# A change to a kernel

A Trainium2 kernel in raw Bass. Each change is traced through the code before it is run; then its result is given, and at the end why.

## The inputs

The reference program's inputs, by name, type and shape:

~~~text
x: float32 [16, 128, 128]
fside_Bx1x1024x16_0: float32 [16, 1, 128, 16]
cond_1024: float32 [16, 128]
L0_cond_W: float32 [128, 128]
L0_cond_fc_bias: float32 [128]
L0_ffn_W1: float32 [512, 128]
L0_ffn_b1: float32 [512]
L0_ffn_W2: float32 [128, 512]
L0_ffn_b2: float32 [128]
L1_cond_Wxz: float32 [128, 128]
L1_cond_bxz: float32 [128]
L1_cond_Whz: float32 [128, 128]
L1_cond_bhz: float32 [128]
L1_cond_Wxr: float32 [128, 128]
L1_cond_bxr: float32 [128]
L1_cond_Whr: float32 [128, 128]
L1_cond_bhr: float32 [128]
L1_cond_Wxh: float32 [128, 128]
L1_cond_bxh: float32 [128]
L1_cond_Whh: float32 [128, 128]
L1_cond_bhh: float32 [128]
L1_cond_Whq: float32 [128, 128]
L1_cond_bhq: float32 [128]
L1_ffn_router_w: float32 [32, 128]
L1_ffn_router_b: float32 [32]
L1_ffn_weights1: float32 [32, 128, 32]
L1_ffn_bias1: float32 [32, 32]
L1_ffn_weights2: float32 [32, 32, 128]
L1_ffn_bias2: float32 [32, 128]
~~~

## The kernel

This version passes the check below. Parts that the changes do not touch are left out, as marked.

~~~python
from contextlib import ExitStack
import numpy as np
import concourse.bass as bass
from concourse import mybir
F32 = mybir.dt.float32
BF16 = mybir.dt.bfloat16
F16 = mybir.dt.float16
U32 = mybir.dt.uint32
ALU = mybir.AluOpType
ACT = mybir.ActivationFunctionType
AX = mybir.AxisListType
B, T, C = 16, 128, 128
R = 16
FF = 4 * C
NF = FF // C
E, HE = 32, 32
NE = E * HE // 128
STEPS = 16
K = T // STEPS
N = STEPS * B
EPS = 1e-5
EXPERT_STEPS = dict(logits=2, best=3, choice=4, penalties=5, turn=6, hidden=7)
LAST_STEPS = dict(logits=2, best=2, choice=3, penalties=3, turn=4, hidden=5)
PRE_GROUPS = [range(0, 4), range(4, 8), range(8, 12), range(12, 14), range(14, 16)]
LOW_RANK_SCALE = 1.0 / (C * R)
KEEP_WARM = 6
OFF = 1e30
V_FC, V_COND, V_B1, V_B2, V_BHQ, V_E1 = 0, 1, 1 + B, 1 + B + NF, 2 + B + NF, 3 + B + NF
NV = V_E1 + NE
WXR, WXZ, WXH, WHR, WHZ, WHH, WHQ = range(7)
GATES = 3
def cols(k, n=N):
    return slice(k * n, (k + 1) * n) if isinstance(k, int) else bass.ds(k * n, n)
def build(nc, xT, vT, early, vectors, ffn, gru, gate_bias, consts, expand, router,
          w1, w2, bias1, bias2, outT):
    ctx = ExitStack()
    with ctx:
        def sb(name, shape, dt=F32):
            return ctx.enter_context(nc.sbuf_tensor(name, shape, dt))
        def bank(name):
            return ctx.enter_context(nc.psum_tensor(name, [128, 512], F32))
        def sem(name):
            return ctx.enter_context(nc.semaphore(name))
# ... lines 44 to 48 left out
        gru_sb = sb("gru_sb", [128, 7, C])
# ... lines 50 to 70 left out
        wq16 = sb("wq16", [128, 2, FF], F16)
# ... lines 72 to 77 left out
        gru_hi = sb("gru_hi", [128, WHQ, C], F16)
        gru_lo = sb("gru_lo", [128, WHQ, C], F16)
# ... lines 80 to 96 left out
        hid = sb("hid", [128, 2, N])
        hid_hi = sb("hid_hi", [128, 4, N], F16)
        hid_lo = sb("hid_lo", [128, 4, N], F16)
        hist = sb("hist", [128, 2, N])
        y_sb = sb("y_sb", [128, N])
        y_hi = sb("y_hi", [128, N], F16)
        y_lo = sb("y_lo", [128, N], F16)
        lg = sb("lg", [128, 2, E])
        top = sb("top", [128, 2, 8])
# ... lines 106 to 110 left out
        y_last = sb("y_last", [128, 2, 128])
        y_last_hi = sb("y_last_hi", [128, 2, 128], F16)
        y_last_lo = sb("y_last_lo", [128, 2, 128], F16)
        lg_last = sb("lg_last", [128, 2, E])
        top_last = sb("top_last", [128, 2, 8])
        idx_last = sb("idx_last", [128, 2, 8], U32)
        pen_last = sb("pen_last", [128, 2, 96], BF16)
        penT_last = sb("penT_last", [E + 3, 2, 128], BF16)
        maskT_last = sb("maskT_last", [96, 2, 128], BF16)
        hid_last_hi = sb("hid_last_hi", [128, 2, NE, 128], F16)
        hid_last_lo = sb("hid_last_lo", [128, 2, NE, 128], F16)
        r_sb = sb("r_sb", [128, 2, B])
        z_sb = sb("z_sb", [128, 2, B])
        cand = sb("cand", [128, 2, B])
        keep = sb("keep", [128, 2, B])
        rh = sb("rh", [128, 2, B])
        zh = sb("zh", [128, 2, B])
        m = sb("m", [128, 2, B])
        rh_p = sb("rh_p", [128, 2, 2, B], F16)
        zh_p = sb("zh_p", [128, 2, 2, B], F16)
        m_p = sb("m_p", [128, 2, 2, B], F16)
        R_bank = [bank("R0"), bank("R1")]
        ZH_bank = [bank("ZH0"), bank("ZH1")]
        F_bank = [bank("F0"), bank("F1")]
        O_bank = bank("O")
        L_bank = bank("L")
        vv_bank = [F_bank[0], F_bank[1], R_bank[0], R_bank[1]]
        pre_bank = [ZH_bank[0], ZH_bank[1], O_bank, L_bank, R_bank[0]]
        maskT_ps = L_bank[:, 320:320 + N // 2].bitcast(BF16)
        last_hid_bank = [R_bank[0], ZH_bank[0], F_bank[0], F_bank[1]]
        last_out_bank = [R_bank[1], ZH_bank[1]]
        x_in = [sem(f"x_in{i}") for i in range(4)]
        v_first_in = sem("v_first_in")
        v_in, early_in, vec_in, ffn_in, gru_in = (sem(n) for n in
            ("v_in", "early_in", "vec_in", "ffn_in", "gru_in"))
        gb_in, const_in, expand_in, router_in, w1_in, w2_in, b2_in = (sem(n) for n in
            ("gb_in", "const_in", "expand_in", "router_in", "w1_in", "w2_in", "b2_in"))
        ones_set = sem("ones_set")
        vv_mm, weff_made, pre_mm, pre_made, g_made = (sem(n) for n in
            ("vv_mm", "weff_made", "pre_mm", "pre_made", "g_made"))
        bias_made, asum_made, gamma_mm, thr_step, below_made, wq_made = (sem(n) for n in
            ("bias_made", "asum_made", "gamma_mm", "thr_step", "below_made", "wq_made"))
        gb_step, b2_step, ident_made, expand_made = (sem(n) for n in
            ("gb_step", "b2_step", "ident_made", "expand_made"))
        ffn_hid_mm, ffn_relu, ffn_out_mm, x1_made = (sem(n) for n in
            ("ffn_hid_mm", "ffn_relu", "ffn_out_mm", "x1_made"))
        proj_mm = sem("proj_mm")
        whq_mm, y2_made, logit_mm, logits_made, top_made, idx_made, pen_made = (sem(n) for n in
            ("whq_mm", "y2_made", "logit_mm", "logits_made", "top_made", "idx_made", "pen_made"))
        turn_mm, masks_made, exp_hid_mm, exp_relu, exp_out_mm, res_made, out_sent = (sem(n) for n in
            ("turn_mm", "masks_made", "exp_hid_mm", "exp_relu", "exp_out_mm", "res_made", "out_sent"))
        r_mm, z_mm, cand_mm = sem("r_mm"), sem("z_mm"), sem("cand_mm")
        r_made, z_made, cand_made = sem("r_made"), sem("z_made"), sem("cand_made")
        keep_made, h_made = sem("keep_made"), sem("h_made")
        rh_full, zh_full, m_full = sem("rh_full"), sem("zh_full"), sem("m_full")
        rh_hi, zh_hi, m_hi = sem("rh_hi"), sem("zh_hi"), sem("m_hi")
        rh_lo, zh_lo, m_lo = sem("rh_lo"), sem("zh_lo"), sem("m_lo")
        gru_hi_made, gru_lo_made = sem("gru_hi_made"), sem("gru_lo_made")
        wq16_made, ffn0_out = sem("wq16_made"), sem("ffn0_out")
        w1_hi_made, w2_hi_made, router_hi_made, w_lo_made = (sem(n) for n in
            ("w1_hi_made", "w2_hi_made", "router_hi_made", "w_lo_made"))
        g_hi_made, g_lo_made, x1_hi_made, x1_lo_made = (sem(n) for n in
            ("g_hi_made", "g_lo_made", "x1_hi_made", "x1_lo_made"))
        ffn_hi, ffn_lo, exp_hi, exp_lo, y_hi_made, y_lo_made = (sem(n) for n in
            ("ffn_hi", "ffn_lo", "exp_hi", "exp_lo", "y_hi_made", "y_lo_made"))
        b1_in, b1_step, b1_rows, b1_ones = (sem(n) for n in ("b1_in", "b1_step", "b1_rows", "b1_ones"))
        last_y_mm, last_y, last_y_hi, last_y_lo, last_logit_mm, last_logits, last_top, last_idx = (
            sem("last_" + n) for n in ("y_mm", "y", "y_hi", "y_lo", "logit_mm", "logits", "top", "idx"))
        last_pen, last_turn_mm, last_masks, last_hid_mm, last_hi, last_lo, last_out_mm, last_res, last_sent = (
            sem("last_" + n) for n in ("pen", "turn_mm", "masks", "hid_mm", "hi", "lo", "out_mm", "res", "sent"))
        block = ctx.enter_context(nc.Block())
        def hist_col(par, t):
            if t < 0:
                par, t = 1 - par, STEPS - 1
            return hist[:, par, t * B:(t + 1) * B]
        @block.sync
        def _(sp):
# ... lines 188 to 195 left out
            def store(f, par):
                sp.wait_ge(res_made, f + 1)
                sp.dma_start(outT[:, cols(f)], res[:, par, :]).then_inc(out_sent, 16)
                sp.wait_ge(out_sent, 16 * f + 48)
# ... lines 200 to 211 left out
        def _(pool):
# ... lines 213 to 216 left out
            def g_low(n):
                pool.wait_ge(g_hi_made, n)
                nc.gpsimd.tensor_tensor(g_lo[:, cols(n)], g[:, cols(n)], g_hi[:, cols(n)],
                                        ALU.subtract).then_inc(g_lo_made, 1)
            def x1_low(n):
                pool.wait_ge(x1_hi_made, n)
                nc.gpsimd.tensor_tensor(x1_lo[:], x1[:, cols(n)], x1_hi[:], ALU.subtract).then_inc(x1_lo_made, 1)
            def ffn_low(n, j):
                pool.wait_ge(ffn_hi, (n - 1) * NF + j + 1)
                nc.gpsimd.tensor_tensor(hid_lo[:, j, :], hid[:, j % 2, :], hid_hi[:, j, :],
                                        ALU.subtract).then_inc(ffn_lo, 1)
            def expert_low(q, c):
                pool.wait_ge(exp_hi, q * NE + c + 1)
                nc.gpsimd.tensor_tensor(hid_lo[:, c % 4, :], hid[:, c % 2, :], hid_hi[:, c % 4, :],
                                        ALU.subtract).then_inc(exp_lo, 1)
            pool.wait_ge(gb_in, 16)
            pool.wait_ge(const_in, 16)
# ... lines 234 to 239 left out
            pool.wait_ge(gb_step, 2)
            t_t(gres[:, 0, :], gsum[:], gpart[:, 0, :], ALU.subtract).then_inc(gb_step, 1)
            pool.wait_ge(gb_step, 3)
            t_s(gpart[:, 1, :], gres[:, 0, :], 0.0, None, ALU.add).then_inc(gb_step, 1)
            pool.wait_ge(gb_step, 4)
            t_t(gres[:, 1, :], gres[:, 0, :], gpart[:, 1, :], ALU.subtract).then_inc(gb_step, 1)
            t_s(gpick[:, 0, :], gpart[:, 0, :], pick[0:3, 0:1], None, ALU.mult).then_inc(gb_step, 1)
            t_s(gpick[:, 1, :], gpart[:, 1, :], pick[0:3, 1:2], None, ALU.mult).then_inc(gb_step, 1)
            pool.wait_ge(gb_step, 7)
            t_s(gpick[:, 2, :], gres[:, 1, :], pick[0:3, 2:3], None, ALU.mult).then_inc(gb_step, 1)
            t_t(gpick[:, 3, :], gpick[:, 0, :], gpick[:, 1, :], ALU.add).then_inc(gb_step, 1)
            pool.wait_ge(gb_step, 9)
            t_t(gbias3[:], gpick[:, 2, :], gpick[:, 3, :], ALU.add).then_inc(gb_step, 1)
            g_low(1)
            def chunk(k, first, experts, ffn, more_g):
                if ffn:
                    for j in range(NF):
# ... lines 257 to 260 left out
                if first:
                    for hi_made, full, hi, lo in ((w1_hi_made, w1_sb[:], w1_hi[:], w1_lo[:]),
                                                  (w2_hi_made, w2_sb[:], w2_hi[:], w2_lo[:]),
                                                  (router_hi_made, router_sb[:, 0, :], router_hi[:], router_lo[:])):
                        pool.wait_ge(hi_made, 1 if hi_made is router_hi_made else 2)
                        nc.gpsimd.tensor_tensor(lo, full, hi, ALU.subtract).then_inc(w_lo_made, 1)
                if experts:
                    for c in range(NE):
# ... lines 269 to 279 left out
        def _(act):
            act.dma_start(wt_sb[:], early).then_inc(early_in, 16)
            act.dma_start(vec[:], vectors).then_inc(vec_in, 16)
            act.dma_start(ffn_sb[:], ffn).then_inc(ffn_in, 16)
            act.dma_start(gru_sb[:], gru).then_inc(gru_in, 16)
            act.dma_start(expand_sb[:], expand).then_inc(expand_in, 16)
            act.dma_start(w1_sb[:], w1).then_inc(w1_in, 16)
            def ffn_hidden_relu(n, j):
                act.wait_ge(ffn_hid_mm, n * NF + j + 1)
                if j >= 2:
                    if isinstance(n, int) and n == 0:
                        act.wait_ge(ffn0_out, j - 1)
                    else:
                        act.wait_ge(ffn_lo, (n - 1) * NF + j - 1)
                nc.scalar.activation(hid[:, j % 2, :], F_bank[j % 2][:, 0:N], ACT.Relu,
                                     bias=vec[:, V_B1 + j:V_B1 + j + 1]).then_inc(ffn_relu, 1)
            def ffn_hidden_high(n, j):
                nc.scalar.activation(hid_hi[:, j, :], F_bank[j % 2][:, 0:N], ACT.Relu,
                                     bias=vec[:, V_B1 + j:V_B1 + j + 1]).then_inc(ffn_hi, 1)
            def y_evacuate(q):
                act.wait_ge(whq_mm, q + 1)
                nc.scalar.activation(y_sb[:], L_bank[:, 0:N], ACT.Identity,
                                     bias=vec[:, V_BHQ:V_BHQ + 1]).then_inc(y2_made, 1)
            def expert_relu(q, c):
                act.wait_ge(exp_hid_mm, q * NE + c + 1)
                if c >= 2:
                    act.wait_ge(exp_lo, q * NE + c - 1)
                nc.scalar.activation(hid[:, c % 2, :], F_bank[c % 2][:, 0:N], ACT.Relu,
                                     bias=vec[:, V_E1 + c:V_E1 + c + 1]).then_inc(exp_relu, 1)
            def last_y_evacuate(h):
                act.wait_ge(last_y_mm, h + 1)
                nc.scalar.activation(y_last[:, h, :], L_bank[:, 0:128], ACT.Identity,
                                     bias=vec[:, V_BHQ:V_BHQ + 1]).then_inc(last_y, 1)
            def last_relu(h, c):
                act.wait_ge(last_hid_mm, h * NE + c + 2)
                nc.scalar.activation(hid_last_hi[:, h, c:c + 2, :],
                                     last_hid_bank[c // 2][:, 0:256].rearrange("p (c n) -> p c n", c=2),
                                     ACT.Relu).then_inc(last_hi, 1)
# ... lines 318 to 321 left out
            for j in range(NF):
                ffn_hidden_relu(0, j)
            def gru_chunk(k, par, experts, ffn, last=False):
                at = LAST_STEPS if last else EXPERT_STEPS
                for t in range(STEPS):
                    p = t % 2
                    act.wait_ge(r_mm, k * STEPS + t + 1)
                    nc.scalar.activation(r_sb[:, p, :], R_bank[par][:, t * B:(t + 1) * B],
                                         ACT.Sigmoid).then_inc(r_made, 1)
                    act.wait_ge(z_mm, k * STEPS + t + 1)
                    nc.scalar.activation(z_sb[:, p, :], ZH_bank[par][:, t * B:(t + 1) * B],
                                         ACT.Sigmoid).then_inc(z_made, 1)
                    if experts and t == 1:
                        y_evacuate(k - 1)
                    if last and t == 9:
                        last_y_evacuate(0)
                    act.wait_ge(cand_mm, k * STEPS + t + 1)
                    nc.scalar.activation(cand[:, p, :], ZH_bank[par][:, N + t * B:N + (t + 1) * B],
                                         ACT.Tanh).then_inc(cand_made, 1)
                    if ffn and t < NF:
                        ffn_hidden_relu(k + 1, t)
                        ffn_hidden_high(k + 1, t)
                    if experts and at["hidden"] <= t < at["hidden"] + NE:
                        expert_relu(k - 1, t - at["hidden"])
                    if last and 13 <= t:
                        last_relu(0, 2 * (t - 13))
# ... lines 348 to 359 left out
        def _(dve):
# ... lines 361 to 371 left out
            def logits(q):
                dve.wait_ge(logit_mm, q + 1)
                nc.vector.tensor_tensor(
                    lg[:], L_bank[:, N:N + 2 * E].rearrange("p (i e) -> p i e", i=2),
                    router_sb[:, 1:2, :].broadcast_to([128, 2, E]), ALU.add).then_inc(logits_made, 1)
            def best_logit(q):
                for i in range(2):
                    nc.vector.max(top[:, i, :], lg[:, i, :]).then_inc(top_made, 1)
            def best_expert(q):
                for i in range(2):
                    nc.vector.max_index(idx[:, i, :], top[:, i, :], lg[:, i, :]).then_inc(idx_made, 1)
            def penalties(q):
                dve.wait_ge(idx_made, 2 * q + 2)
                for i in range(2):
                    nc.vector.tensor_scalar(pen[:, i, :], const_sb[:, 128:224], idx[:, i, 0:1], 1.0,
                                            ALU.is_equal, ALU.subtract).then_inc(pen_made, 1)
            def masks(q):
                dve.wait_ge(turn_mm, q + 1)
                nc.vector.tensor_copy(penT[:], maskT_ps[0:E, :]).then_inc(masks_made, 1)
                nc.vector.tensor_scalar(maskT[:], maskT_ps[0:96, :], 1.0, None, ALU.add).then_inc(masks_made, 1)
            def finish(f, par):
                dve.wait_ge(exp_out_mm, f * NE + NE)
                dve.wait_ge(out_sent, 16 * f + 16)
                nc.vector.scalar_tensor_tensor(out=res[:, par, :], in0=O_bank[:, 0:N], scalar=0.0,
                                               in1=x1[:, cols(f)], op0=ALU.max,
                                               op1=ALU.add).then_inc(res_made, 1)
            def g_high(n):
                nc.vector.tensor_scalar(g_hi[:, cols(n)], g[:, cols(n)], 1.0, None, ALU.mult).then_inc(g_hi_made, 1)
            def x1_high(n):
                dve.wait_ge(x1_made, n + 1)
                nc.vector.tensor_scalar(x1_hi[:], x1[:, cols(n)], 1.0, None, ALU.mult).then_inc(x1_hi_made, 1)
            def y_high(q):
                dve.wait_ge(y2_made, q + 1)
                nc.vector.tensor_copy(y_hi[:], y_sb[:]).then_inc(y_hi_made, 1)
            def y_low(q):
                dve.wait_ge(y_hi_made, q + 1)
                nc.vector.tensor_tensor(y_lo[:], y_sb[:], y_hi[:], ALU.subtract).then_inc(y_lo_made, 1)
            def expert_high(q, c):
                dve.wait_ge(exp_relu, q * NE + c + 1)
                if c >= 4:
                    dve.wait_ge(exp_out_mm, q * NE + c - 3)
                nc.vector.tensor_copy(hid_hi[:, c % 4, :], hid[:, c % 2, :]).then_inc(exp_hi, 1)
            def last_y_high(h):
                dve.wait_ge(last_y, h + 1)
                nc.vector.tensor_copy(y_last_hi[:, h, :], y_last[:, h, :]).then_inc(last_y_hi, 1)
            def last_y_low(h):
                dve.wait_ge(last_y_hi, h + 1)
                nc.vector.tensor_tensor(y_last_lo[:, h, :], y_last[:, h, :], y_last_hi[:, h, :],
                                        ALU.subtract).then_inc(last_y_lo, 1)
            def last_best_logit(h):
                dve.wait_ge(last_logit_mm, h + 1)
                nc.vector.tensor_tensor(lg_last[:, h, :], L_bank[:, N:N + E], router_sb[:, 1, :],
                                        ALU.add).then_inc(last_logits, 1)
                dve.wait_ge(last_logits, h + 1)
                nc.vector.max(top_last[:, h, :], lg_last[:, h, :]).then_inc(last_top, 1)
            def last_best_expert(h):
                dve.wait_ge(last_top, h + 1)
                nc.vector.max_index(idx_last[:, h, :], top_last[:, h, :], lg_last[:, h, :]).then_inc(last_idx, 1)
            def last_penalties(h):
                dve.wait_ge(last_idx, h + 1)
                nc.vector.tensor_scalar(pen_last[:, h, :], const_sb[:, 128:224], idx_last[:, h, 0:1], 1.0,
                                        ALU.is_equal, ALU.subtract).then_inc(last_pen, 1)
            def make_last_masks(h):
                dve.wait_ge(last_turn_mm, h + 1)
                nc.vector.tensor_copy(penT_last[0:E, h, :], maskT_ps[0:E, 0:128]).then_inc(last_masks, 1)
                nc.vector.tensor_scalar(maskT_last[:, h, :], maskT_ps[0:96, 0:128], 1.0, None,
                                        ALU.add).then_inc(last_masks, 1)
            def last_low(h, c):
                dve.wait_ge(last_hi, (h * NE + c) // 2 + 1)
                nc.vector.scalar_tensor_tensor(
                    out=hid_last_lo[:, h, c:c + 2, :],
                    in0=last_hid_bank[c // 2][:, 0:256].rearrange("p (c n) -> p c n", c=2), scalar=0.0,
                    in1=hid_last_hi[:, h, c:c + 2, :], op0=ALU.max, op1=ALU.subtract).then_inc(last_lo, 1)
            def last_finish(h):
                dve.wait_ge(last_out_mm, h + 1)
                if h == 0:
                    dve.wait_ge(out_sent, K * 16)
                half = slice(h * 128, (h + 1) * 128)
                nc.vector.scalar_tensor_tensor(
                    out=res[:, (K - 1) % 2, half], in0=last_out_bank[h][:, 0:128], scalar=0.0,
                    in1=x1[:, (K - 1) * N + h * 128:(K - 1) * N + (h + 1) * 128],
                    op0=ALU.max, op1=ALU.add).then_inc(last_res, 1)
            nc.vector.memset(res[:], 0.0).then_inc(out_sent, 32)
            dve.wait_ge(vec_in, 16)
            nc.vector.tensor_scalar(seq_bias[:], vec[:, V_COND:V_COND + B], vec[:, V_FC:V_FC + 1], None,
                                    ALU.add).then_inc(bias_made, 1)
            h0 = vec[:, V_COND:V_COND + B]
            nc.vector.tensor_copy(hist[:, 1, (STEPS - 1) * B:N], h0).then_inc(h_made, 1)
            nc.vector.tensor_copy(m_p[:, 0, 0, :], h0).then_inc(m_hi, 1)
            dve.wait_ge(m_hi, 1)
            nc.vector.tensor_tensor(m_p[:, 0, 1, :], h0, m_p[:, 0, 0, :], ALU.subtract).then_inc(m_lo, 1)
            def effective_weights(i):
                dve.wait_ge(vv_mm, i + 1)
                nc.vector.scalar_tensor_tensor(
                    out=weff[:, 4 * i:4 * i + 4, :],
                    in0=vv_bank[i][:].rearrange("p (b c) -> p b c", b=4), scalar=LOW_RANK_SCALE,
                    in1=wt_sb[:].rearrange("p (o c) -> p o c", o=1).broadcast_to([128, 4, C]),
                    op0=ALU.mult, op1=ALU.add).then_inc(weff_made, 1)
            def pre_activations(i):
                dve.wait_ge(pre_mm, i + 1)
                if i >= 3:
                    dve.wait_ge(g_made, i - 2)
                seqs, n = PRE_GROUPS[i], len(PRE_GROUPS[i])
                nc.vector.tensor_tensor(
                    pre[:, i % 3, 0:n, :], pre_bank[i][:, 0:n * T].rearrange("p (b t) -> p b t", b=n),
                    seq_bias[:, seqs.start:seqs.stop].rearrange("p (b o) -> p b o", o=1).broadcast_to([128, n, T]),
                    ALU.add).then_inc(pre_made, 1)
            def below_threshold(w):
                nc.vector.tensor_scalar(below[:, w, :], ffn_sb[:, w, :], nthr[:, w:w + 1], None,
                                        ALU.is_lt).then_inc(below_made, 1)
            def ternary(w):
                dve.wait_ge(below_made, w + 1)
                nc.vector.scalar_tensor_tensor(out=wq[:, w, :], in0=ffn_sb[:, w, :], scalar=thr[:, w:w + 1],
                                               in1=below[:, w, :], op0=ALU.is_gt,
                                               op1=ALU.subtract).then_inc(wq_made, 1)
            dve.wait_ge(early_in, 16)
            effective_weights(0)
# ... lines 489 to 495 left out
            nc.vector.tensor_scalar(gam[:], F_bank[0][:, 0:2], 1.0 / (FF * C), EPS,
                                    ALU.mult, ALU.add).then_inc(thr_step, 1)
            dve.wait_ge(thr_step, 1)
            nc.vector.tensor_scalar(thr[:], gam[:], 0.5, None, ALU.mult).then_inc(thr_step, 1)
            nc.vector.tensor_scalar(nthr[:], gam[:], -0.5, None, ALU.mult).then_inc(thr_step, 1)
            dve.wait_ge(thr_step, 3)
            dve.wait_ge(bias_made, 1)
# ... lines 503 to 509 left out
            dve.wait_ge(wq_made, 2)
            nc.vector.tensor_copy(wq16[:], wq[:]).then_inc(wq16_made, 1)
            dve.wait_ge(gru_in, 16)
            nc.vector.tensor_copy(gru_hi[:], gru_sb[:, 0:WHQ, :]).then_inc(gru_hi_made, 1)
            dve.wait_ge(gru_hi_made, 1)
            nc.vector.tensor_tensor(gru_lo[:], gru_sb[:, 0:WHQ, :], gru_hi[:], ALU.subtract).then_inc(gru_lo_made, 1)
            dve.wait_ge(g_made, len(PRE_GROUPS))
            g_high(1)
            x1_evacuate(0)
            def router_constants(t):
                if t == 1:
                    nc.vector.tensor_copy(ident[:], const_sb[:, 0:128]).then_inc(ident_made, 1)
                if t in (2, 3):
                    dve.wait_ge(expand_in, 16)
                    half = slice((t - 2) * 512, (t - 1) * 512)
                    nc.vector.tensor_scalar(expand_off[0:E, half], expand_sb[:, half], OFF, None,
                                            ALU.mult).then_inc(expand_made, 1)
                if t in (5, 7):
                    dve.wait_ge(w1_in, 16)
# ... lines 529 to 540 left out
                if t == 7:
                    dve.wait_ge(b2_step, 1)
                    nc.vector.tensor_tensor(b2res[:, 0, :], b2_sb[:], b2part[:, 0, :], ALU.subtract).then_inc(b2_step, 1)
                if t == 10:
                    dve.wait_ge(b2_step, 2)
                    nc.vector.tensor_copy(b2part[:, 1, :], b2res[:, 0, :]).then_inc(b2_step, 1)
                if t == 11:
                    dve.wait_ge(b2_step, 3)
                    nc.vector.tensor_tensor(b2res[:, 1, :], b2res[:, 0, :], b2part[:, 1, :], ALU.subtract).then_inc(b2_step, 1)
                if t == 13:
                    dve.wait_ge(b2_step, 4)
# ... lines 552 to 557 left out
            def bias1_parts(quarter, i):
                at = cols(quarter)
                if i == 0:
                    dve.wait_ge(b1_in, 16)
                else:
                    dve.wait_ge(b1_step, 5 * quarter + i)
                parts, rest = b1part[:, :, at], b1res[:, :, at]
                if i == 0:
                    ins = nc.vector.tensor_copy(parts[:, 0, :], b1_sb[:, at])
                if i == 1:
                    ins = nc.vector.tensor_tensor(rest[:, 0, :], b1_sb[:, at], parts[:, 0, :], ALU.subtract)
                if i == 2:
                    ins = nc.vector.tensor_copy(parts[:, 1, :], rest[:, 0, :])
                if i == 3:
                    ins = nc.vector.tensor_tensor(rest[:, 1, :], rest[:, 0, :], parts[:, 1, :], ALU.subtract)
                if i == 4:
                    ins = nc.vector.tensor_copy(parts[:, 2, :], rest[:, 1, :])
                ins.then_inc(b1_step, 1)
            def gru_chunk(k, par, first, experts, ffn, fin, more_g, last=False):
                at = LAST_STEPS if last else EXPERT_STEPS
                for t in range(STEPS):
                    p, q = t % 2, (t + 1) % 2
                    h_old, h_new = hist_col(par, t - 1), hist_col(par, t)
                    step = k * STEPS + t
                    dve.wait_ge(h_made, step + 1)
                    dve.wait_ge(r_made, step + 1)
                    nc.vector.tensor_tensor(rh_p[:, p, 0, :], r_sb[:, p, :], h_old, ALU.mult).then_inc(rh_hi, 1)
                    nc.vector.tensor_tensor(rh[:, p, :], r_sb[:, p, :], h_old, ALU.mult).then_inc(rh_full, 1)
                    dve.wait_ge(rh_full, step + 1)
                    nc.vector.tensor_tensor(rh_p[:, p, 1, :], rh[:, p, :], rh_p[:, p, 0, :],
                                            ALU.subtract).then_inc(rh_lo, 1)
                    dve.wait_ge(z_made, step + 1)
                    nc.vector.tensor_tensor(zh_p[:, q, 0, :], z_sb[:, p, :], h_old, ALU.mult).then_inc(zh_hi, 1)
                    nc.vector.tensor_tensor(zh[:, q, :], z_sb[:, p, :], h_old, ALU.mult).then_inc(zh_full, 1)
                    if experts and t == at["choice"]:
                        dve.wait_ge(top_made, 2 * k)
                    nc.vector.tensor_scalar(keep[:, p, :], z_sb[:, p, :], -1.0, 1.0,
                                            ALU.mult, ALU.add).then_inc(keep_made, 1)
                    dve.wait_ge(zh_full, step + 1)
                    nc.vector.tensor_tensor(zh_p[:, q, 1, :], zh[:, q, :], zh_p[:, q, 0, :],
                                            ALU.subtract).then_inc(zh_lo, 1)
                    if experts and t == 1:
                        y_high(k - 1)
                    if experts and t == at["choice"]:
                        best_expert(k - 1)
                    if last and t == 9:
                        last_y_high(0)
                    if ffn and t == 5:
                        x1_high(k + 1)
                    dve.wait_ge(keep_made, step + 1)
                    dve.wait_ge(cand_made, step + 1)
                    nc.vector.tensor_tensor(m_p[:, q, 0, :], keep[:, p, :], cand[:, p, :], ALU.mult).then_inc(m_hi, 1)
                    nc.vector.tensor_tensor(m[:, q, :], keep[:, p, :], cand[:, p, :], ALU.mult).then_inc(m_full, 1)
                    dve.wait_ge(m_full, step + 1)
                    nc.vector.tensor_tensor(m_p[:, q, 1, :], m[:, q, :], m_p[:, q, 0, :],
                                            ALU.subtract).then_inc(m_lo, 1)
                    if experts and t == at["best"] and not last:
                        dve.wait_ge(logits_made, k)
                    nc.vector.tensor_tensor(h_new, zh[:, q, :], m[:, q, :], ALU.add).then_inc(h_made, 1)
                    if fin and t == 0:
                        finish(k - 2, par)
                    if experts and t == at["logits"]:
                        logits(k - 1)
                    if last and t == at["best"]:
                        dve.wait_ge(logits_made, k)
                    if ffn and t == 4:
                        x1_evacuate(k + 1)
                    if last and t == 12:
                        make_last_masks(0)
                    if experts:
                        if t == 1:
# ... lines 629 to 637 left out
                    if more_g and t == 9:
                        g_high(k + 2)
                    if first:
                        router_constants(t)
                    if fin and more_g and 10 <= t < 15:
                        bias1_parts(k - 2, t - 10)
                    if last and t == 9:
                        last_y_low(0)
                    if last and t == 10:
                        last_best_logit(0)
                    if last and t == 11:
# ... lines 649 to 674 left out
        def _(pe):
            mm = nc.tensor.matmul
            def three(out, w_hi, w_lo, a_hi, a_lo, stop, wait_lo=None, start=False):
                mm(out, w_lo, a_hi, start=start, stop=False)
                mm(out, w_hi, a_hi, start=False, stop=False)
                if wait_lo:
                    pe.wait_ge(*wait_lo)
                return mm(out, w_hi, a_lo, start=False, stop=stop)
            def ffn_hidden(n, j):
                if j >= 2:
                    pe.wait_ge(ffn_relu, n * NF + j - 1)
                w = wq16[:, 0, j * 128:(j + 1) * 128]
                mm(F_bank[j % 2][:, 0:N], w, g_hi[:, cols(n)], start=True, stop=False)
                mm(F_bank[j % 2][:, 0:N], w, g_lo[:, cols(n)], start=False, stop=True).then_inc(ffn_hid_mm, 1)
            def ffn_out(n, j):
                w = wq16[:, 1, j * 128:(j + 1) * 128]
                pe.wait_ge(ffn_hi, (n - 1) * NF + j + 1)
                mm(O_bank[:, 0:N], w, hid_hi[:, j, :], start=(j == 0), stop=False)
                pe.wait_ge(ffn_lo, (n - 1) * NF + j + 1)
                i = mm(O_bank[:, 0:N], w, hid_lo[:, j, :], start=False, stop=(j == NF - 1))
                if j == NF - 1:
                    i.then_inc(ffn_out_mm, 1)
            def projection(par, gate):
                return [R_bank[par][:, 0:N], ZH_bank[par][:, 0:N], ZH_bank[par][:, N:2 * N]][gate]
            def project_bias(par, gate):
                mm(projection(par, gate), gbias3[:, gate * C:(gate + 1) * C], ones3[:], start=(gate < 2), stop=False,
                   skip_group_check=True)
            def project_first(gate):
                mm(projection(0, gate), gru_sb[:, WXR + gate, :], x1[:, cols(0)], start=False, stop=False,
                   skip_group_check=True)
            def project_high(n, par, gate):
                if gate == 0:
                    pe.wait_ge(x1_hi_made, n)
                mm(projection(par, gate), gru_lo[:, WXR + gate, :], x1_hi[:], start=False, stop=False,
                   skip_group_check=True)
                mm(projection(par, gate), gru_hi[:, WXR + gate, :], x1_hi[:], start=False, stop=False,
                   skip_group_check=True)
            def project_low(n, par, gate):
                if gate == 0:
                    pe.wait_ge(x1_lo_made, n)
                mm(projection(par, gate), gru_hi[:, WXR + gate, :], x1_lo[:], start=False, stop=False,
                   skip_group_check=True)
            def whq(q, par, half):
                at = slice(half * (N // 2), (half + 1) * (N // 2))
                i = mm(L_bank[:, at], gru_sb[:, WHQ, :], hist[:, par, at], start=True, stop=True)
                if half == 1:
                    i.then_inc(whq_mm, 1)
            def router_logits(q):
                pe.wait_ge(y_lo_made, q + 1)
                for i in range(2):
                    out, tok = L_bank[:, N + i * E:N + (i + 1) * E], slice(i * 128, (i + 1) * 128)
                    mm(out, y_lo[:, tok], router_hi[:], start=True, stop=False)
                    mm(out, y_hi[:, tok], router_hi[:], start=False, stop=False)
                    ins = mm(out, y_hi[:, tok], router_lo[:], start=False, stop=True)
                ins.then_inc(logit_mm, 1)
            def turn_masks(q):
                pe.wait_ge(pen_made, 2 * q + 2)
                for i in range(2):
                    ins = nc.tensor.transpose(maskT_ps[0:96, i * 128:(i + 1) * 128], pen[:, i, :], ident[:])
                ins.then_inc(turn_mm, 1)
# ... lines 735 to 743 left out
            def expert_bias2(q):
                pe.wait_ge(masks_made, 2 * q + 2)
                mm(O_bank[:, 0:N], bias2_3[:], maskT[:], start=True, stop=False)
            def expert_out(q, c):
                pe.wait_ge(exp_hi, q * NE + c + 1)
                three(O_bank[:, 0:N], w2_hi[:, c, :], w2_lo[:, c, :], hid_hi[:, c % 4, :], hid_lo[:, c % 4, :],
                      c == NE - 1, (exp_lo, q * NE + c + 1)).then_inc(exp_out_mm, 1)
            def last_whq(h):
                mm(L_bank[:, 0:128], gru_sb[:, WHQ, :], hist[:, (K - 1) % 2, h * 128:(h + 1) * 128],
                   start=True, stop=True).then_inc(last_y_mm, 1)
            def last_router_logits(h):
                pe.wait_ge(last_y_lo, h + 1)
                out = L_bank[:, N:N + E]
                mm(out, y_last_lo[:, h, :], router_hi[:], start=True, stop=False)
                mm(out, y_last_hi[:, h, :], router_hi[:], start=False, stop=False)
                mm(out, y_last_hi[:, h, :], router_lo[:], start=False, stop=True).then_inc(last_logit_mm, 1)
            def last_turn_masks(h):
                pe.wait_ge(last_pen, h + 1)
                nc.tensor.transpose(maskT_ps[0:96, 0:128], pen_last[:, h, :], ident[:]).then_inc(last_turn_mm, 1)
            def last_hidden(h, c):
                if h == 1 and c % 2 == 0:
                    pe.wait_ge(last_lo, c // 2 + 1)
                out = last_hid_bank[c // 2][:, (c % 2) * 128:(c % 2 + 1) * 128]
                block_c = slice(c * 128, (c + 1) * 128)
                three(out, w1_hi[:, block_c], w1_lo[:, block_c], y_last_hi[:, h, :], y_last_lo[:, h, :],
                      False, start=True)
                if c == 0:
                    pe.wait_ge(last_masks, 2 * h + 2)
                mm(out, expand_off[:, block_c], penT_last[:, h, :], start=False, stop=True).then_inc(last_hid_mm, 1)
            def last_out(h, c):
                out = last_out_bank[h][:, 0:128]
                if c == 0:
                    mm(out, bias2_3[:], maskT_last[:, h, :], start=True, stop=False)
                if c % 2 == 0:
                    pe.wait_ge(last_lo, (h * NE + c) // 2 + 1)
                ins = three(out, w2_hi[:, c, :], w2_lo[:, c, :], hid_last_hi[:, h, c, :],
                            hid_last_lo[:, h, c, :], c == NE - 1)
                if c == NE - 1:
                    ins.then_inc(last_out_mm, 1)
            def product(out, gate, part, low=False):
                if not low:
                    mm(out, gru_lo[:, WHR + gate, :], part, start=False, stop=False, skip_group_check=True)
                return mm(out, gru_hi[:, WHR + gate, :], part, start=False, stop=low, skip_group_check=True)
            def low_rank(i):
                for b in range(4 * i, 4 * i + 4):
                    ins = mm(vv_bank[i][:, (b % 4) * C:(b % 4 + 1) * C], v_sb[:, b, :], v_sb[:, b, :],
                             start=True, stop=True)
                ins.then_inc(vv_mm, 1)
            def pre_product(i):
                seqs = PRE_GROUPS[i]
                pe.wait_ge(weff_made, seqs.start // 4 + 1)
                pe.wait_ge(x_in[seqs.start // 4], 16)
                for j, b in enumerate(seqs):
                    ins = mm(pre_bank[i][:, j * T:(j + 1) * T], weff[:, b, :], x_sb[:, b, :],
                             start=True, stop=True)
                ins.then_inc(pre_mm, 1)
# ... lines 800 to 805 left out
            pe.wait_ge(ones_set, 2)
            mm(F_bank[0][:, 0:2], ones[:], asum[:], start=True, stop=True).then_inc(gamma_mm, 1)
            for i in range(len(PRE_GROUPS)):
                pre_product(i)
            pe.wait_ge(below_made, 1)
            for _ in range(KEEP_WARM):
                mm(F_bank[1][:], below[:, 0, 0:128], below[:, 0, :], start=True, stop=True)
            pe.wait_ge(g_made, len(PRE_GROUPS))
            pe.wait_ge(wq_made, 1)
            def first_hidden(j):
                if j >= 2:
                    pe.wait_ge(ffn_relu, j - 1)
                mm(F_bank[j % 2][:, 0:N], wq[:, 0, j * 128:(j + 1) * 128], g[:, cols(0)],
                   start=True, stop=True).then_inc(ffn_hid_mm, 1)
            def first_out(j):
                pe.wait_ge(ffn_relu, j + 1)
                mm(O_bank[:, 0:N], wq[:, 1, j * 128:(j + 1) * 128], hid[:, j % 2, :],
                   start=(j == 0), stop=(j == NF - 1)).then_inc(ffn0_out, 1)
# ... lines 824 to 828 left out
                if j + 2 < NF:
                    first_hidden(j + 2)
            pe.wait_ge(gru_in, 16)
            pe.wait_ge(gb_step, 10)
            for gate in range(GATES):
                project_bias(0, gate)
            pe.wait_ge(x1_made, 1)
            project_first(0)
            pe.wait_ge(gru_lo_made, 1)
            pe.wait_ge(wq16_made, 1)
            def gru_chunk(k, par, first, experts, ffn, fin, last=False):
                when = LAST_STEPS if last else EXPERT_STEPS
                for t in range(STEPS):
                    q = t % 2
                    step = k * STEPS + t
                    at = slice(t * B, (t + 1) * B)
                    r_out, z_out = R_bank[par][:, at], ZH_bank[par][:, at]
                    if ffn and t == 0:
                        pe.wait_ge(g_lo_made, k + 1)
                    if not (first and t == 0):
                        pe.wait_ge(zh_lo, step)
                        product(r_out, 0, zh_p[:, q, 0, :])
                        product(r_out, 0, zh_p[:, q, 1, :], low=True)
                    pe.wait_ge(m_hi, step + 1)
                    product(r_out, 0, m_p[:, q, 0, :])
                    if not (first and t == 0):
                        product(z_out, 1, zh_p[:, q, 0, :])
                        product(z_out, 1, zh_p[:, q, 1, :], low=True)
                        product(z_out, 1, m_p[:, q, 0, :])
                    pe.wait_ge(m_lo, step + 1)
                    product(r_out, 0, m_p[:, q, 1, :], low=True).then_inc(r_mm, 1)
                    if first and t == 0:
                        project_first(1)
                        project_first(2)
                        product(z_out, 1, m_p[:, q, 0, :])
                    product(z_out, 1, m_p[:, q, 1, :], low=True).then_inc(z_mm, 1)
                    if ffn and t < NF:
                        ffn_hidden(k + 1, t)
                    if experts and t == 0:
                        whq(k - 1, 1 - par, 0)
                    if fin and t == 1:
                        pe.wait_ge(res_made, k - 1)
                    if ffn and t == 4:
                        for gate in range(GATES):
                            project_bias(1 - par, gate)
                    if ffn and t == 6:
                        project_high(k + 1, 1 - par, 0)
                    if experts and t == when["turn"]:
                        turn_masks(k - 1)
                    if experts and when["hidden"] <= t < when["hidden"] + NE:
                        expert_hidden(k - 1, t - when["hidden"])
                    if ffn and t == 15:
                        project_high(k + 1, 1 - par, 2)
                        project_low(k + 1, 1 - par, 2)
                    if last and t == 10:
                        last_router_logits(0)
                    if last and 13 <= t:
                        last_hidden(0, 2 * (t - 13))
                        last_hidden(0, 2 * (t - 13) + 1)
                    pe.wait_ge(z_made, step + 1)
                    pe.wait_ge(rh_hi, step + 1)
                    c_out = ZH_bank[par][:, N + t * B:N + (t + 1) * B]
                    product(c_out, 2, rh_p[:, q, 0, :])
                    pe.wait_ge(rh_lo, step + 1)
                    product(c_out, 2, rh_p[:, q, 1, :], low=True).then_inc(cand_mm, 1)
                    if experts and t == 0:
                        whq(k - 1, 1 - par, 1)
                    if experts and t == when["logits"]:
                        router_logits(k - 1)
                    if ffn and 1 <= t < 1 + NF:
                        ffn_out(k + 1, t - 1)
                    if ffn and t == 6:
                        project_low(k + 1, 1 - par, 0)
                        project_high(k + 1, 1 - par, 1)
                    if ffn and t == 7:
                        project_low(k + 1, 1 - par, 1)
                    if experts and t == when["hidden"]:
                        expert_bias2(k - 1)
                    if last and t == 12:
                        last_turn_masks(0)
                    out_block = t - when["hidden"] - (2 if last and t > 8 else 1)
                    if experts and 0 <= out_block < NE and not (last and t == 8):
                        expert_out(k - 1, out_block)
                    if last and t == 15:
                        last_hidden(0, 6)
                        last_hidden(0, 7)
                    if last and t == 8:
                        last_whq(0)
            gru_chunk(0, 0, True, False, True, False)
            for s, n in ((ident_made, 1), (expand_made, 2), (w_lo_made, 3), (b2_step, 8)):
                pe.wait_ge(s, n)
            gru_chunk(1, 1, False, True, True, False)
            with pe.Fori(1, K // 2 - 1) as j:
                gru_chunk(2 * j, 0, False, True, True, True)
                gru_chunk(2 * j + 1, 1, False, True, True, True)
            gru_chunk(K - 2, 0, False, True, True, True)
            pe.wait_ge(b1_rows, 48)
            pe.wait_ge(b1_ones, 1)
            gru_chunk(K - 1, (K - 1) % 2, False, True, False, True, last=True)
            pe.wait_ge(h_made, K * STEPS + 1)
            last_whq(1)
# ... lines 930 to 941 left out
def kernel(x, fside_Bx1x1024x16_0, cond_1024, L0_cond_W, L0_cond_fc_bias, L0_ffn_W1, L0_ffn_b1,
# ... lines 943 to 952 left out
    arrays = {
# ... lines 954 to 962 left out
        "consts": np.concatenate([np.eye(128, dtype=f32), np.tile(np.arange(E, dtype=f32), (128, 3)),
# ... lines 964 to 973 left out
    args = [nc.dram_tensor(n, v.shape, mybir.dt.from_np(v.dtype), kind="ExternalInput").ap()
            for n, v in arrays.items()]
    out = nc.dram_tensor("outT", (C, T * B), F32, kind="ExternalOutput").ap()
# ... lines 977 to 980 left out
~~~

## The check

Each version is built for the chip and then run in the instruction-level simulator with its race detector on. The run must end, and the outputs must be finite and agree with the reference within bounds. A version can fail by a data race, a semaphore race, a deadlock, NaN or inf, wrong values, a read of memory that it has not written, or a refusal by the build. The simulator fills memory that was never written with NaN and refuses most reads of bytes that still belong to an earlier tile.

## Change 1, to the kernel above

~~~diff
--- before.py
+++ after.py
@@ -126,9 +126,7 @@
         rh = sb("rh", [128, 2, B])
         zh = sb("zh", [128, 2, B])
         m = sb("m", [128, 2, B])
-        rh_p = sb("rh_p", [128, 2, 2, B], F16)
         zh_p = sb("zh_p", [128, 2, 2, B], F16)
-        m_p = sb("m_p", [128, 2, 2, B], F16)
         R_bank = [bank("R0"), bank("R1")]
         ZH_bank = [bank("ZH0"), bank("ZH1")]
         F_bank = [bank("F0"), bank("F1")]
@@ -162,9 +160,8 @@
         r_mm, z_mm, cand_mm = sem("r_mm"), sem("z_mm"), sem("cand_mm")
         r_made, z_made, cand_made = sem("r_made"), sem("z_made"), sem("cand_made")
         keep_made, h_made = sem("keep_made"), sem("h_made")
-        rh_full, zh_full, m_full = sem("rh_full"), sem("zh_full"), sem("m_full")
-        rh_hi, zh_hi, m_hi = sem("rh_hi"), sem("zh_hi"), sem("m_hi")
-        rh_lo, zh_lo, m_lo = sem("rh_lo"), sem("zh_lo"), sem("m_lo")
+        rh_made, zh_made, m_made = sem("rh_made"), sem("zh_made"), sem("m_made")
+        zh_hi, zh_lo = sem("zh_hi"), sem("zh_lo")
         gru_hi_made, gru_lo_made = sem("gru_hi_made"), sem("gru_lo_made")
         wq16_made, ffn0_out = sem("wq16_made"), sem("ffn0_out")
         w1_hi_made, w2_hi_made, router_hi_made, w_lo_made = (sem(n) for n in
@@ -457,9 +454,7 @@
                                     ALU.add).then_inc(bias_made, 1)
             h0 = vec[:, V_COND:V_COND + B]
             nc.vector.tensor_copy(hist[:, 1, (STEPS - 1) * B:N], h0).then_inc(h_made, 1)
-            nc.vector.tensor_copy(m_p[:, 0, 0, :], h0).then_inc(m_hi, 1)
-            dve.wait_ge(m_hi, 1)
-            nc.vector.tensor_tensor(m_p[:, 0, 1, :], h0, m_p[:, 0, 0, :], ALU.subtract).then_inc(m_lo, 1)
+            nc.vector.tensor_copy(m[:, 0, :], h0).then_inc(m_made, 1)
             def effective_weights(i):
                 dve.wait_ge(vv_mm, i + 1)
                 nc.vector.scalar_tensor_tensor(
@@ -581,19 +576,15 @@
                     step = k * STEPS + t
                     dve.wait_ge(h_made, step + 1)
                     dve.wait_ge(r_made, step + 1)
-                    nc.vector.tensor_tensor(rh_p[:, p, 0, :], r_sb[:, p, :], h_old, ALU.mult).then_inc(rh_hi, 1)
-                    nc.vector.tensor_tensor(rh[:, p, :], r_sb[:, p, :], h_old, ALU.mult).then_inc(rh_full, 1)
-                    dve.wait_ge(rh_full, step + 1)
-                    nc.vector.tensor_tensor(rh_p[:, p, 1, :], rh[:, p, :], rh_p[:, p, 0, :],
-                                            ALU.subtract).then_inc(rh_lo, 1)
+                    nc.vector.tensor_tensor(rh[:, p, :], r_sb[:, p, :], h_old, ALU.mult).then_inc(rh_made, 1)
                     dve.wait_ge(z_made, step + 1)
                     nc.vector.tensor_tensor(zh_p[:, q, 0, :], z_sb[:, p, :], h_old, ALU.mult).then_inc(zh_hi, 1)
-                    nc.vector.tensor_tensor(zh[:, q, :], z_sb[:, p, :], h_old, ALU.mult).then_inc(zh_full, 1)
+                    nc.vector.tensor_tensor(zh[:, q, :], z_sb[:, p, :], h_old, ALU.mult).then_inc(zh_made, 1)
                     if experts and t == at["choice"]:
                         dve.wait_ge(top_made, 2 * k)
                     nc.vector.tensor_scalar(keep[:, p, :], z_sb[:, p, :], -1.0, 1.0,
                                             ALU.mult, ALU.add).then_inc(keep_made, 1)
-                    dve.wait_ge(zh_full, step + 1)
+                    dve.wait_ge(zh_made, step + 1)
                     nc.vector.tensor_tensor(zh_p[:, q, 1, :], zh[:, q, :], zh_p[:, q, 0, :],
                                             ALU.subtract).then_inc(zh_lo, 1)
                     if experts and t == 1:
@@ -606,13 +597,10 @@
                         x1_high(k + 1)
                     dve.wait_ge(keep_made, step + 1)
                     dve.wait_ge(cand_made, step + 1)
-                    nc.vector.tensor_tensor(m_p[:, q, 0, :], keep[:, p, :], cand[:, p, :], ALU.mult).then_inc(m_hi, 1)
-                    nc.vector.tensor_tensor(m[:, q, :], keep[:, p, :], cand[:, p, :], ALU.mult).then_inc(m_full, 1)
-                    dve.wait_ge(m_full, step + 1)
-                    nc.vector.tensor_tensor(m_p[:, q, 1, :], m[:, q, :], m_p[:, q, 0, :],
-                                            ALU.subtract).then_inc(m_lo, 1)
+                    nc.vector.tensor_tensor(m[:, q, :], keep[:, p, :], cand[:, p, :], ALU.mult).then_inc(m_made, 1)
                     if experts and t == at["best"] and not last:
                         dve.wait_ge(logits_made, k)
+                    dve.wait_ge(m_made, step + 2)
                     nc.vector.tensor_tensor(h_new, zh[:, q, :], m[:, q, :], ALU.add).then_inc(h_made, 1)
                     if fin and t == 0:
                         finish(k - 2, par)
@@ -780,10 +768,15 @@
                             hid_last_lo[:, h, c, :], c == NE - 1)
                 if c == NE - 1:
                     ins.then_inc(last_out_mm, 1)
-            def product(out, gate, part, low=False):
-                if not low:
-                    mm(out, gru_lo[:, WHR + gate, :], part, start=False, stop=False, skip_group_check=True)
-                return mm(out, gru_hi[:, WHR + gate, :], part, start=False, stop=low, skip_group_check=True)
+            def product(out, gate, addend):
+                return mm(out, gru_sb[:, WHR + gate, :], addend, start=False, stop=True, skip_group_check=True)
+            def product_parts(out, gate, parts):
+                mm(out, gru_lo[:, WHR + gate, :], parts[:, 0, :], start=False, stop=False, skip_group_check=True)
+                mm(out, gru_hi[:, WHR + gate, :], parts[:, 0, :], start=False, stop=False, skip_group_check=True)
+                mm(out, gru_hi[:, WHR + gate, :], parts[:, 1, :], start=False, stop=False, skip_group_check=True)
+            def keep_warm(out, n):
+                for _ in range(n):
+                    mm(out[:], wq16[:, 0, 0:128], wq16[:, 1, :], start=True, stop=True)
             def low_rank(i):
                 for b in range(4 * i, 4 * i + 4):
                     ins = mm(vv_bank[i][:, (b % 4) * C:(b % 4 + 1) * C], v_sb[:, b, :], v_sb[:, b, :],
@@ -838,30 +831,30 @@
             pe.wait_ge(wq16_made, 1)
             def gru_chunk(k, par, first, experts, ffn, fin, last=False):
                 when = LAST_STEPS if last else EXPERT_STEPS
+                warm_a = [0, 1, 1, 1, 0, 2, 0, 0] + 8 * [0]
+                warm_b = [1, 1, 1, 1, 1, 2, 1, 1] + 8 * [0]
+                if first:
+                    warm_a, warm_b = warm_a[:7] + 9 * [2], warm_b[:7] + 9 * [2]
+                if last:
+                    warm_a, warm_b = [1, 2, 2, 2, 2] + 11 * [0], [1, 2, 1, 2, 2] + 11 * [0]
                 for t in range(STEPS):
                     q = t % 2
                     step = k * STEPS + t
                     at = slice(t * B, (t + 1) * B)
                     r_out, z_out = R_bank[par][:, at], ZH_bank[par][:, at]
+                    idle_bank = R_bank[1 - par] if t < 4 else F_bank[0] if t < 7 or first else L_bank
                     if ffn and t == 0:
                         pe.wait_ge(g_lo_made, k + 1)
                     if not (first and t == 0):
                         pe.wait_ge(zh_lo, step)
-                        product(r_out, 0, zh_p[:, q, 0, :])
-                        product(r_out, 0, zh_p[:, q, 1, :], low=True)
-                    pe.wait_ge(m_hi, step + 1)
-                    product(r_out, 0, m_p[:, q, 0, :])
-                    if not (first and t == 0):
-                        product(z_out, 1, zh_p[:, q, 0, :])
-                        product(z_out, 1, zh_p[:, q, 1, :], low=True)
-                        product(z_out, 1, m_p[:, q, 0, :])
-                    pe.wait_ge(m_lo, step + 1)
-                    product(r_out, 0, m_p[:, q, 1, :], low=True).then_inc(r_mm, 1)
+                        product_parts(r_out, 0, zh_p[:, q])
+                        product_parts(z_out, 1, zh_p[:, q])
+                    pe.wait_ge(m_made, step + 1)
+                    product(r_out, 0, m[:, q, :]).then_inc(r_mm, 1)
                     if first and t == 0:
                         project_first(1)
                         project_first(2)
-                        product(z_out, 1, m_p[:, q, 0, :])
-                    product(z_out, 1, m_p[:, q, 1, :], low=True).then_inc(z_mm, 1)
+                    product(z_out, 1, m[:, q, :]).then_inc(z_mm, 1)
                     if ffn and t < NF:
                         ffn_hidden(k + 1, t)
                     if experts and t == 0:
@@ -885,12 +878,11 @@
                     if last and 13 <= t:
                         last_hidden(0, 2 * (t - 13))
                         last_hidden(0, 2 * (t - 13) + 1)
+                    keep_warm(idle_bank, warm_a[t])
                     pe.wait_ge(z_made, step + 1)
-                    pe.wait_ge(rh_hi, step + 1)
+                    pe.wait_ge(rh_made, step + 1)
                     c_out = ZH_bank[par][:, N + t * B:N + (t + 1) * B]
-                    product(c_out, 2, rh_p[:, q, 0, :])
-                    pe.wait_ge(rh_lo, step + 1)
-                    product(c_out, 2, rh_p[:, q, 1, :], low=True).then_inc(cand_mm, 1)
+                    product(c_out, 2, rh[:, q, :]).then_inc(cand_mm, 1)
                     if experts and t == 0:
                         whq(k - 1, 1 - par, 1)
                     if experts and t == when["logits"]:
@@ -914,6 +906,7 @@
                         last_hidden(0, 7)
                     if last and t == 8:
                         last_whq(0)
+                    keep_warm(idle_bank, warm_b[t])
             gru_chunk(0, 0, True, False, True, False)
             for s, n in ((ident_made, 1), (expand_made, 2), (w_lo_made, 3), (b2_step, 8)):
                 pe.wait_ge(s, n)
~~~

### Trace

1. The hunks in order.
- Buffers `rh_p` and `m_p` (F16) go; `zh_p`, `rh`, `zh`, `m` stay.
- Semaphores `*_full`, `rh_hi`, `m_hi`, `rh_lo`, `m_lo` go; `rh_made`, `zh_made`, `m_made` come; `zh_hi`, `zh_lo` stay.
- The initial state goes to `m[:, 0, :]` with `m_made` +1.
- DVE writes a single fp32 `rh`, then `zh_p` and `zh` as before.
- DVE writes a single fp32 `m`; `dve.wait_ge(m_made, step + 2)` stands before `h_new`.
- `product` becomes one fp32 matmul with `gru_sb`; `product_parts` does three F16 matmuls; `keep_warm` writes 512 columns of a bank.
- PE per step: `zh` parts into `r_out` and `z_out`, then the `m_made` wait, then the `m` products. Lists `warm_a`, `warm_b` and `idle_bank` are new.
- The candidate product waits `z_made` and `rh_made` once.
- `keep_warm(idle_bank, warm_b[t])` ends each step.

2. Are the counts of `m_made` right? The initial copy gives 1 and step s gives s + 2. PE waits `step + 1`: 1 at step 0, 2 at step 1, 128 at step 127. DVE waits `step + 2` after its own increment: 2 at step 0, 129 at step 127. Each value is reached by its own writer. `zh_made` and `rh_made` reach `step + 1` in step `step`, as waited.

3. Who writes the new operands before their first read? Step 0 reads `m[:, 0, :]`, written by the initial copy. Step 1 has q = 1 on PE, and DVE wrote slot q = (0+1)%2 = 1 at step 0. `rh[:, q, :]` on PE has q = t%2, equal to DVE's p. `gru_sb` is guarded by `pe.wait_ge(gru_in, 16)`. An fp32 pair is already used by `project_first`. `wq16` is covered by `pe.wait_ge(wq16_made, 1)`; its slices are 128 and 512 columns of F16, and the output is 512 fp32, one bank.

4. Can DVE overwrite `m` or `rh` too early? `m` slot 0 is rewritten at step 1 after `z_made` 2, which follows `z_mm` 2 and hence PE's step 0 products. `rh` slot 0 is rewritten at step 2; DVE passed `cand_made` 1 in step 0, after `cand_mm` 1. `zh_p[:, q]` written at step s is read at s+1 and rewritten at s+2 after `z_made` s+3. These reuses are ordered.

5. Is DVE's read after its own write safe? `h_new` reads `m` after `m_made` step+2 and `zh` after `zh_made`. The low part of `zh_p` reads `zh_p[:, q, 0, :]` after `zh_made`, incremented by the next instruction on the same strict FIFO queue. No removed wait is missing on this engine.

6. `keep_warm` on `R_bank[1 - par]`, t < 4. In chunk 0 this is R1, last read by DVE in `effective_weights(3)`; `pre_product(4)` waits `weff_made` 14//4+1 = 4. In later chunks ACT's last read is the r sigmoid of step 16k−1; PE waits `zh_lo` ≥ 16k, whose DVE writer had waited `r_made` 16k. The next real use is `project_bias` at t == 4 with `start=(gate < 2)`, later in PE order. Closed, also for the last chunk, where R0 is next needed by `last_hidden` at t = 13.

7. `keep_warm` on `F_bank[0]`, t = 4..6. ACT reads the bank twice for j = 2, `ffn_hidden_relu` and `ffn_hidden_high`. `ffn_out(k+1, 2)` at t = 3 waits the matching `ffn_hi`. In the last chunk at t = 4 the former reader is `expert_relu` c = 6 of the previous chunk; `expert_out` waited `exp_hi`, which follows it. For the first chunk t = 7..15 has no expert work in F0. Its next `ffn_hidden` starts afresh.

8. `keep_warm` on `L_bank` happens only at t = 7, `warm_b[7] = 1`. Could DVE still be reading `maskT_ps`? `expert_bias2(k - 1)` runs earlier in that step at t == 7 and waits `masks_made` 2q+2. Logits and y were read before that chain. The following `whq` uses `start=True`. No live data is lost.

9. Which waits protect ZH? That bank, for one `par`, holds z in columns 0:256 and the candidate in 256:512. ACT reads z at `ZH_bank[par][:, t * B...]`, and PE waits `z_made` before writing `c_out` to the same bank. ACT also reads the candidate for Tanh from `ZH_bank[par][:, N + t * B...]`, signalled by `cand_made`; only DVE waits for that.
 In the old code the first z write of the next step stood behind `pe.wait_ge(m_hi, step + 1)`. DVE increments that only after `dve.wait_ge(cand_made, ...)`, so Tanh had finished. Only `r_out`, in another bank, was written earlier.

10. What orders the first z write now? `product_parts(z_out, 1, zh_p[:, q])` stands after `pe.wait_ge(zh_lo, step)` and before `pe.wait_ge(m_made, step + 1)`. DVE increments `zh_lo` before it reaches `dve.wait_ge(cand_made, step + 1)`.
 Take chunk 0, t = 1. PE issues the candidate product of step 0 (`cand_mm` 1), one warm matmul into R1, then needs `zh_lo` ≥ 1. That needs `z_made` 1 and DVE work, not `cand_made` 1. PE writes three products into R0, then ZH0 columns 16:32. ACT, released by `cand_mm` 1, reads ZH0 columns 256:272 for Tanh. Bytes differ, but bank and quadrants are the same.

11. Does another wait close it in a middle step? At chunk 2, t = 9, PE passes `expert_out` waits on `exp_hi` and `exp_lo` in step 8. In that step ACT issues Tanh before `expert_relu(k - 1, 1)`, but `expert_out(…, 0)` waits for block 0, whose relu was issued at t = 7; it does not cover step 8's Tanh. At t = 14 going to 15 the same offset holds. In chunk 0 from t = 5 on, ffn waits are absent altogether. Nothing printed waits `cand_made` on PE or implies it before `z_out`. The Trainium skill's PSUM page says any two engines on one bank and quadrant at once collide, even at disjoint columns, and asks for guards by bank.

12. Is the accumulation still right? R and Z columns receive bias with `start=True`, then adds with `start=False`; `stop=True` changes no bits. Precision rises with fp32 products. Some regions of DVE's and PE's chunk code are left out and could hold old names; nothing is concluded from them.

13. Weighing: counts, slots and the filler banks close. The open point is Tanh's read of `ZH_bank[par]` against the next step's `zh` products into z, which lost the wait that came through `m_hi`. It recurs from step 1 on. The expected failure is a PSUM bank conflict; the remaining doubt is whether the detector holds distinct columns of one bank to be a conflict.

Verdict before the run: it fails with a data race (chance of passing: 23 in 100).

### Result

The version failed with a data race.

~~~text
PsumBankConflict: PSUM bank conflict (core 0): PE WRITE(ZH0) and the earlier Activation READ(ZH0) both use PSUM bank 2, partitions 0-31, and nothing orders them: the earlier instruction is Activation instruction #18 and engine PE is only synchronized with Activation instructions through #17.
Prior Instruction I-400 : ACT Activation wait:S[cand_mm]>=1 out=[dt.float32@cand_set:[[32, 128], [1, 16]]] in=[dt.float32@ZH0_set+256:[[512, 128], [1, 16]], 0, 1, 0] func=ActivationFunctionType.Tanh  update:S[cand_made]++1
Current Instruction I-3418 :  PE Matmult out=[dt.float32@ZH0_set+16:[[512, 128], [1, 16]]] in=[dt.float16@zh_p_set+32:[[64, 128], [1, 16]], dt.float16@gru_lo_set+512:[[768, 128], [1, 128]]] start_tensor_calc=False stop_tensor_calc=False tile_size=(128, 128) tile_position=(0, 0) 
~~~

## Trying a fix

Steps 9 to 11 found it: PE's write at `ZH0_set+16` is the first matmul of `product_parts(z_out, 1, ...)` at step 1, the read at `ZH0_set+256` is step 0's Tanh, number #18. The z parts must follow `pe.wait_ge(m_made, step + 1)`, whose increment comes after `cand_made`; the r parts may stay.

~~~diff
--- before.py
+++ after.py
@@ -849,5 +849,4 @@
                         pe.wait_ge(zh_lo, step)
                         product_parts(r_out, 0, zh_p[:, q])
-                        product_parts(z_out, 1, zh_p[:, q])
                     pe.wait_ge(m_made, step + 1)
                     product(r_out, 0, m[:, q, :]).then_inc(r_mm, 1)
@@ -855,4 +854,6 @@
                         project_first(1)
                         project_first(2)
+                    else:
+                        product_parts(z_out, 1, zh_p[:, q])
                     product(z_out, 1, m[:, q, :]).then_inc(z_mm, 1)
                     if ffn and t < NF:
~~~

At `step`, `m_made` at `step + 1` implies `cand_made` at `step`, so the previous Tanh is over before PE touches that ZH bank. `z_mm` still follows every z product, so the reuse of `zh_p` stays guarded by `z_made`, and no count changes. The `else` skips only the first step, which has no `zh` parts. The remaining risk is a second fault hidden so far, in the filler writes to `F_bank[0]` or `L_bank`, or in left-out lines. Chance of passing: 86 in 100.

The patched version passed the check.

The pass bears out that the z parts behind `m_made` order the bank; the patched version was not run on a chip. It cures the fault. The z parts no longer run while PE awaits `m_made`; the early R parts, fp32 products and warm matmuls stay. A `pe.wait_ge(cand_made, step)` before the early z parts would also order them after the Tanh; no run tested that.

## Why change 1 failed

The rule that decides the case is on the Trainium skill's PSUM page: two engines must be ordered per bank and quadrant, even at disjoint columns. Before the change, `pe.wait_ge(m_hi, step + 1)` stood in front of every z product, and DVE raised `m_hi` behind its `cand_made` wait.

A chip would be harmed whenever the accesses overlap: the page reports `PSUM_COLLISION`, status 1004 and mostly wrong data for the reader. How often they would overlap here is not run.

The trace in hindsight. The forecast before the first run was right. Step 10 decided it, naming the Tanh, both column ranges and the wait that falls short; step 9 named the lost protection.

Step 11 has false words: "In chunk 0 from t = 5 on, ffn waits are absent altogether". At t = 6 `project_high(k + 1, 1 - par, 0)` waits `x1_hi_made` and `project_low(k + 1, 1 - par, 0)` waits `x1_lo_made`. DVE calls `x1_high` at t = 5, before that step's `cand_made` wait, so neither covers the Tanh of step 5 or 6, and the finding stands.

The result settles the doubt in step 13: the checker does count distinct columns of one bank as a conflict. The patched version keeps the warm matmuls, which agrees with steps 6 to 8.

To carry over. When matmuls are moved ahead of a semaphore wait, list every other engine that may still read or write the target PSUM bank in the same quadrants, other columns included, and check that a wait in front of the moved matmuls follows the completion of each such access.
